# A change to a kernel

A Trainium2 kernel in Tile. Each change is traced through the code before it is run; then its result is given, and at the end why.

## The kernel

This version passes the check below. Parts that the changes do not touch are left out, as marked.

~~~python
import math
from contextlib import ExitStack
import numpy as np
import concourse.bass as bass
import concourse.tile as tile
from concourse import mybir
from concourse._compat import with_exitstack
F32 = mybir.dt.float32
I32 = mybir.dt.int32
AF = mybir.ActivationFunctionType
ALU = mybir.AluOpType
AX = mybir.AxisListType
P = 128
B, S, D = 4, 1024, 128
NH, HD = 16, 8
NE, FC = 8, 4
NT = S // P
HALF = 512
HIDC = 3
LN_EPS = 1e-5
GN_EPS = 1e-5 * 64
L2_EPS = 1e-6
STAGES = (
    "l0_ffn", "l0_attn", "l0_ffn",
    "l1_ffn", "l1_attn", "l1_ffn",
    "l2_ffn", "l2_attn", "l2_ffn",
    "l3_ffn", "l3_attn", "l3_ffn",
)
def _pack(items):
    cols = []
    for _, a in items:
        a = np.asarray(a)
        a = a.reshape(a.shape[0], -1)
        if a.shape[0] < P:
            a = np.concatenate([a, np.zeros((P - a.shape[0], a.shape[1]), a.dtype)], 0)
        cols.append(a)
    return np.ascontiguousarray(np.concatenate(cols, 1))
def _where(items):
    at, out = 0, {}
    for name, a in items:
        shape = np.shape(a)
        n = int(np.prod(shape[1:]))
        out[name] = (at, n, shape)
        at += n
    return out
def _constants():
    p = np.arange(P)
    f = np.float32
    n8, n16 = np.arange(8), np.arange(16)
    t = np.arange(P)
    c0 = [
        ("ident", np.eye(P, dtype=f)),
        ("mean", np.full((P, P), 1.0 / P, f)),
        ("sel8", np.broadcast_to(np.eye(8, dtype=f) / P, (P, 8, 8))),
        ("bsel8", np.repeat(np.eye(8, dtype=f)[:, :, None], P, 2)),
        ("rev", np.broadcast_to((8 - n8).astype(f), (P, 8))),
    ]
    d = (p % 32) - 1
    ok = (d >= 0) & (d < HD)
    dd = np.where(ok, d, 0)
    freqs = np.power(f(10000.0), -np.arange(0, HD, 2, dtype=f) / f(HD)).astype(f)
    angles = (np.arange(S, dtype=f)[:, None] * freqs).astype(f)
    sin, cos = np.sin(angles).astype(f), np.cos(angles).astype(f)
    sign = np.where(dd < HD // 2, -1.0, 1.0).astype(f)
    c1 = [
        ("cos", np.where(ok[:, None], cos.T[dd // 2], 0).astype(f)),
        ("sin", np.where(ok[:, None], sin.T[dd // 2] * sign[:, None], 0).astype(f)),
        ("ones", (p % 32 == 0).astype(f)[:, None]),
        (
            "sels",
            ((p % 32 == 0)[:, None, None] & (n16 == 4 * np.arange(4)[:, None] + p[:, None, None] // 32)).astype(f),
        ),
        ("bsels", (n16[:, None, None] == 4 * np.arange(4)[:, None] + p // 32).astype(f)),
    ]
    n = np.maximum(t[None, :] - p[:, None], 0)
    bits = ((n[:, None, :] >> np.arange(7)[:, None]) & 1).astype(f)
    c2 = [("bit", bits), ("nobit", 1 - bits), ("causal", (t[None, :] >= p[:, None]).astype(f))]
    h = p // HD
    c3 = [
        ("gmean", (h[:, None] == h[None, :]).astype(f) / HD),
        ("sely", (p == (h * HD)[:, None, None] + n8[:, None]).astype(f)),
        ("selg", (p == n8[:, None] * NH + h[:, None, None]).astype(f) / HD),
        ("bselg", (p[:, None, None] == n8[:, None] * NH + h).astype(f)),
    ]
    return {"c0": c0, "c1": c1, "c2": c2, "c3": c3}
def _col(v):
    return np.asarray(v).reshape(-1, 1)
def _moe_pack(w1, w2):
    w2 = w2.reshape(FC, P, NE, D).transpose(1, 2, 0, 3).reshape(P, NE, FC * D)
    return np.concatenate([w1, w2], 2)
def _packs(i):
    bc = np.broadcast_to
    l0m = [("w", _moe_pack(i["L0_ffn_w1"].transpose(2, 0, 1), i["L0_ffn_w2"].transpose(2, 0, 1)))]
    l0s = [
        ("rw", i["L0_ffn_router_w"].T),
        ("b1", i["L0_ffn_b1"].reshape(NE, FC, P).transpose(2, 0, 1)),
        ("b2", i["L0_ffn_b2"]),
    ]
    l0a = [
        ("wqkv", np.concatenate([i["L0_attn_Wq"].T, i["L0_attn_Wk"].T, i["L0_attn_Wv"].T], 1)),
        ("wfc", i["L0_attn_Wfc"].T),
    ]
    l1f = [
        ("wg", i["L1_ffn_w_gate"].T),
        ("wu", i["L1_ffn_w_up"].T),
        ("wd", i["L1_ffn_w_down"].T.reshape(HIDC, P, D).transpose(1, 0, 2)),
    ]
    w = i["L1_attn_w_qkv"]
    turned = [2 * d + 1 if d < HD // 2 else 2 * d - HD for d in range(HD)]
    def padded(w, order):
        out = np.zeros((P, 4, 4, 32), w.dtype)
        out[:, :, :, 1 : 1 + HD] = w.reshape(P, 4, 4, HD)[..., order]
        return out.reshape(P, 4, P)
    wo = np.zeros((4, 4, 32, D), w.dtype)
    wo[:, :, 1 : 1 + HD] = i["L1_attn_w_out"].reshape(4, 4, HD, D)
    straight = list(range(HD))
    l1a = [
        ("wq", padded(w[:, :D], straight)),
        ("wqt", padded(w[:, :D], turned)),
        ("wk", padded(w[:, D : 2 * D], straight)),
        ("wkt", padded(w[:, D : 2 * D], turned)),
        ("wv", w[:, 2 * D :]),
        ("wo", wo.reshape(4, P, D).transpose(1, 0, 2)),
        ("bo", _col(i["L1_attn_b_out"])),
    ]
    l2m = [("w", _moe_pack(i["L2_ffn_w1"].transpose(1, 0, 2), i["L2_ffn_w2"].transpose(1, 0, 2)))]
    l2s = [
        ("rw", i["L2_ffn_router_w"]),
        ("rb", bc(i["L2_ffn_router_b"], (P, NE))),
        ("b1", i["L2_ffn_b1"].reshape(NE, FC, P).transpose(2, 0, 1)),
        ("b2", i["L2_ffn_b2"]),
    ]
    l2a = [
        ("wq", i["L2_attn_Wq"].T),
        ("wkv", np.concatenate([i["L2_attn_Wk"].T, i["L2_attn_Wv"].T], 1)),
        ("bq", _col(i["L2_attn_bq"])),
        ("bk", _col(i["L2_attn_bk"])),
        ("bkv", bc(np.concatenate([i["L2_attn_bk"], i["L2_attn_bv"]]), (P, 2 * D))),
        ("gamma", bc(np.asarray(i["L2_attn_gamma"]).reshape(1, 1), (P, 1))),
    ]
    l3f = [
        ("wr", i["L3_ffn_W_r"].T),
        ("wk", i["L3_ffn_W_k"].T),
        ("wv", i["L3_ffn_W_v"].T),
        ("mur", _col(i["L3_ffn_mu_r"])),
        ("muk", _col(i["L3_ffn_mu_k"])),
    ]
    a = {k[8:]: v for k, v in i.items() if k.startswith("L3_attn_")}
    wv = a["W_v"].reshape(P, NH, HD).transpose(0, 2, 1)
    l3a = [
        ("maa", np.concatenate([_col(a["time_maa_" + x]) for x in "xwkvrg"], 1)),
        ("w1", a["time_maa_w1"]),
        ("w2", a["time_maa_w2"][:4].reshape(P, D)),
        ("w2l", a["time_maa_w2"][4]),
        ("td", _col(a["time_decay"])),
# ... lines 156 to 158 left out
        ("wr", a["W_r"]),
        ("wk", a["W_k"]),
        ("wv", bc(wv[..., None], (P, HD, NH, HD)).reshape(P, HD, P)),
        ("wg", a["W_g"]),
        ("wo", a["W_o"]),
        ("lng", _col(a["ln_gamma"])),
        ("lnb", _col(a["ln_beta"])),
    ]
    return {
        **_constants(),
        "l0m": l0m, "l0s": l0s, "l0a": l0a, "l1f": l1f, "l1a": l1a,
        "l2m": l2m, "l2s": l2s, "l2a": l2a, "l3f": l3f, "l3a": l3a,
    }
class Macaron:
    def __init__(self, ctx, tc, x, out, packs, where):
        self.tc, self.nc = tc, tc.nc
        self.x, self.out, self.packs, self.where = x, out, packs, where
        pool = lambda name, bufs, **k: ctx.enter_context(tc.tile_pool(name=name, bufs=bufs, **k))
        self.res = pool("res", 1)
        self.wpool = pool("weights", 1)
        self.lnp = pool("ln", 2)
        self.ps = pool("ps", 3, space=bass.MemoryType.PSUM)
        self.acc = pool("acc", 2, space=bass.MemoryType.PSUM)
        self.n = 0
    def name(self, s):
        self.n += 1
        return f"{s}_{self.n}"
    def t(self, pool, shape, tag, dtype=F32, **k):
        return pool.tile(shape, dtype, tag=tag, name=self.name(tag), **k)
    def big(self, shape=(P, S)):
        return self.t(self.ps, list(shape), "big")
    def bank(self, shape=(P, HALF)):
        return self.t(self.acc, list(shape), "bank")
    def mm(self, out, lhsT, rhs, start=True, stop=True):
        self.nc.tensor.matmul(out, lhsT, rhs, start=start, stop=stop)
    def proj(self, w, x, shape=(P, S)):
        o = self.big(shape)
        for h in range(2):
            c = slice(h * HALF, (h + 1) * HALF)
            self.mm(o[:, c], w, x[:, c])
        return o
    def load(self, name, pool=None, tag=None, pieces=1):
        src = self.packs[name]
        n = src.shape[1]
        sb = self.t(pool or self.wpool, [P, n], tag or name, dtype=src.dtype)
        step = n // pieces
        for i in range(pieces):
            c = slice(i * step, n if i == pieces - 1 else (i + 1) * step)
            (self.nc.sync if i % 2 == 0 else self.nc.gpsimd).dma_start(out=sb[:, c], in_=src[:, c])
        parts = {}
        for part, (at, size, shape) in self.where[name].items():
            v = sb[: shape[0], at : at + size]
            if len(shape) == 3:
                v = v.rearrange("p (a b) -> p a b", b=shape[2])
            parts[part] = v
        return parts
    def ln(self, b, pad=False):
        nc, c = self.nc, self.c0
        X = self.X[b]
        mean = self.proj(c["mean"], X)
        xc = self.t(self.lnp, [P, S], "xc")
        nc.vector.tensor_tensor(xc, X, mean, ALU.subtract)
        sq = self.t(self.lnp, [P, S], "sq", bufs=1)
        nc.scalar.activation(sq, xc, AF.Square)
        r = self.rstd(sq, c["sel8"], 8, self.eps_ln)
        bc = self.spread(r, c["bsel8"])
        xn = self.t(self.lnp, [P, S + 1], "xn")
        if pad:
            nc.gpsimd.memset(xn[:, 0:1], 0.0)
        nc.vector.tensor_tensor(xn[:, 1:], xc, bc, ALU.mult)
        return xn if pad else xn[:, 1:]
    def rstd(self, sq, sel, rows, eps):
        nc = self.nc
        var = self.bank((rows, P))
        for i in range(NT):
            self.mm(var, sel[:, i, :], sq[:, i * P : (i + 1) * P], start=i == 0, stop=i == NT - 1)
        std = self.t(self.lnp, [rows, P], f"std{rows}")
        nc.scalar.activation(std, var, AF.Sqrt, bias=eps[:rows])
        r = self.t(self.lnp, [rows, P], f"rstd{rows}")
        nc.vector.reciprocal(r, std)
        return r
    def spread(self, r, bsel):
        bc = self.big()
        for i in range(NT):
            self.mm(bc[:, i * P : (i + 1) * P], bsel[:, i, :], r)
        return bc
    def add_half(self, b, c, o):
        X = self.X[b]
        self.nc.vector.scalar_tensor_tensor(X[:, c], o, 0.5, X[:, c], ALU.mult, ALU.add)
    def gates(self, wp, m, xn):
# ... lines 249 to 254 left out
        big = lambda tag: self.t(wp, full, tag)
        small = lambda tag: self.t(wp, [P, NT, 1], tag)
        wide = lambda a: a.to_broadcast(full)
        L = big("g_l")
# ... lines 259 to 262 left out
        rev = wide(self.c0["rev"].unsqueeze(1))
        def top(L, n):
            top = small(f"g_m{n}")
            v.tensor_reduce(top, L, AX.X, ALU.max)
            at = big(f"g_a{n}")
            v.tensor_tensor(at, L, wide(top), ALU.is_equal)
            v.tensor_tensor(at, at, rev, ALU.mult)
            first = small(f"g_f{n}")
            v.tensor_reduce(first, at, AX.X, ALU.max)
            one = big(f"g_o{n}")
            v.tensor_tensor(one, at, wide(first), ALU.is_equal)
            return top, one
# ... lines 275 to 281 left out
        p1 = small("g_p1")
        v.tensor_scalar(p1, e, 1.0, None, ALU.add)
        v.reciprocal(p1, p1)
        p2 = small("g_p2")
# ... lines 286 to 296 left out
    def moe(self, w, m, func):
        nc = self.nc
        with self.tc.tile_pool(name=self.name("moe"), bufs=2) as wp:
# ... lines 300 to 306 left out
                    def down(e, hs):
                        for fc in range(FC):
                            self.mm(
                                o, w[:, e, HALF + fc * D : HALF + (fc + 1) * D], hs[:, fc, :],
                                start=False, stop=e == NE - 1 and fc == FC - 1,
                            )
# ... lines 313 to 339 left out
    def l0_attn(self, m):
        nc = self.nc
        scale = 1.0 / math.sqrt(HD)
        with self.tc.tile_pool(name=self.name("l0a"), bufs=3) as wp:
            for b in range(B):
                xn = self.ln(b)
                for half in range(2):
# ... lines 347 to 381 left out
                    nc.scalar.copy(oS, oT)
                    y = self.bank()
                    self.mm(y, m["wfc"], oS)
                    c = slice(half * HALF, (half + 1) * HALF)
                    nc.vector.tensor_tensor(self.X[b][:, c], self.X[b][:, c], y, ALU.add)
    def l1_weights(self):
        nc = self.nc
        with self.tc.tile_pool(name="l1int", bufs=1) as ip:
            raw = self.load("l1f", ip)
            out = {}
            for k, r in raw.items():
                out[k] = self.t(self.wpool, [P, HIDC, P], f"l1f_{k}")
                flat = r if len(r.shape) == 2 else r.rearrange("p a b -> p (a b)")
                nc.vector.tensor_scalar(
                    out[k].rearrange("p a b -> p (a b)"), flat, float(np.float32(1.0 / 127.0)), None, ALU.mult
                )
        return out
    def l1_ffn(self, m):
        nc = self.nc
        with self.tc.tile_pool(name=self.name("l1f"), bufs=2) as wp:
            for b in range(B):
                xn = self.ln(b)
                h = self.t(wp, [P, HIDC, S], "h")
                for i in range(HIDC):
                    g = self.proj(m["wg"][:, i, :], xn)
                    s = self.t(wp, [P, S], "s")
                    nc.scalar.activation(s, g, AF.Silu)
                    u = self.proj(m["wu"][:, i, :], xn)
                    nc.vector.tensor_tensor(h[:, i, :], s, u, ALU.mult)
                for half in range(2):
                    c = slice(half * HALF, (half + 1) * HALF)
                    o = self.bank()
                    for i in range(HIDC):
                        self.mm(o, m["wd"][:, i, :], h[:, i, c], start=i == 0, stop=i == HIDC - 1)
                    self.add_half(b, c, o)
    def l1_attn(self, m, c1):
        nc = self.nc
        scale = HD ** -0.5
        HR = HD + 1
        with self.tc.tile_pool(name="l1a", bufs=2) as wp:
            va = self.t(wp, [P, NT, NH, 32], "va", bufs=1)
            nc.gpsimd.memset(va, 0.0)
            nc.gpsimd.memset(va[:, :, :, 0:1], 1.0)
            tops = [self.t(wp, [P, NT, 4, 32], f"top{i}", bufs=1) for i in range(2)]
            for z in tops:
                nc.gpsimd.memset(z, 0.0)
            def rotated(w, wt, g4, xn, first, tag):
                a = self.proj(w[:, g4, :], xn)
                t1 = self.t(wp, [P, S], "rot1", bufs=1)
                nc.vector.tensor_tensor(t1, c1["cos"], a, ALU.mult)
                a = self.proj(wt[:, g4, :], xn)
                t2 = self.t(wp, [P, S], "rot2", bufs=1)
                nc.vector.tensor_tensor(t2, c1["sin"], a, ALU.mult)
                out = self.t(wp, [P, S], tag)
                if first:
                    nc.vector.scalar_tensor_tensor(out, t1, c1["ones"], t2, ALU.add, ALU.add)
                else:
                    nc.vector.tensor_tensor(out, t1, t2, ALU.add)
                return out
            def scores(b, g4, xn):
                q = rotated(m["wq"], m["wqt"], g4, xn, False, "q")
                k = rotated(m["wk"], m["wkt"], g4, xn, True, "k")
                top = tops[g4 % 2]
                for it in range(NT):
                    for pair in range(2):
                        heads = (2 * pair, 2 * pair + 1)
                        s = {g: self.big() for g in heads}
                        for h in range(2):
                            c = slice(h * HALF, (h + 1) * HALF)
                            for g in heads:
                                rows = slice(32 * g, 32 * g + HR)
                                self.mm(s[g][:, c], q[rows, it * P : (it + 1) * P], k[rows, c])
                        for g in heads:
                            nc.vector.tensor_reduce(top[:, it, g, 0:1], s[g], AX.X, ALU.max, negate=True)
                tp = self.big()
                for it in range(NT):
                    self.mm(tp[:, it * P : (it + 1) * P], top[:, it].rearrange("p g r -> p (g r)"), self.c0["ident"])
                qm = self.t(wp, [P, S], "qm")
                nc.vector.tensor_tensor(qm, q, tp, ALU.add)
                return qm, k
            def attend(g4, qm, k, on):
                for half in range(2):
                    c = slice(half * HALF, (half + 1) * HALF)
                    o = self.bank()
                    def values(jt, ps):
                        for pair in range(2):
                            for j in range(2):
                                g = 2 * pair + j
                                self.mm(
                                    o[32 * g : 32 * g + 32, :], va[:, jt, 4 * g4 + g, :], ps[pair][:, j, :],
                                    start=jt == 0, stop=jt == NT - 1,
                                )
                    pending = None
                    for jt in range(NT):
                        ps = []
                        for pair in range(2):
                            s = self.big((P, 2, HALF))
                            for j in range(2):
                                g = 2 * pair + j
                                rows = slice(32 * g, 32 * g + HR)
                                self.mm(s[:, j, :], k[rows, jt * P : (jt + 1) * P], qm[rows, c])
                            e = self.t(wp, [P, 2, HALF], "e", bufs=4)
                            nc.scalar.activation(e, s, AF.Exp, scale=scale)
                            ps.append(e)
                        if pending:
                            values(*pending)
                        pending = (jt, ps)
                    values(*pending)
                    os = self.t(wp, [P, HALF], "os")
                    nc.scalar.copy(os, o)
                    sums = self.bank((16, P))
                    for i in range(4):
                        self.mm(sums, c1["sels"][:, i, :], os[:, i * P : (i + 1) * P], start=i == 0, stop=i == 3)
                    r = self.t(wp, [16, P], "rs")
                    nc.vector.reciprocal(r, sums)
                    bc = self.bank()
                    for i in range(4):
                        self.mm(bc[:, i * P : (i + 1) * P], c1["bsels"][:, i, :], r)
                    nc.vector.tensor_tensor(on[:, g4, c], os, bc, ALU.mult)
            for b in range(B):
                xn = self.ln(b)
                for half in range(2):
                    vp = self.bank((P, 4, D))
                    for i in range(4):
                        at = (half * 4 + i) * P
                        self.mm(vp[:, i, :], xn[:, at : at + P], m["wv"])
                    for i in range(4):
                        nc.scalar.copy(
                            va[:, half * 4 + i, :, 1 : 1 + HD], vp[:, i, :].rearrange("p (h d) -> p h d", d=HD)
                        )
                on = self.t(wp, [P, 4, S], "on", bufs=1)
                for g4 in range(4):
                    attend(g4, *scores(b, g4, xn), on)
                for half in range(2):
                    c = slice(half * HALF, (half + 1) * HALF)
                    y = self.bank()
                    for g4 in range(4):
                        self.mm(y, m["wo"][:, g4, :], on[:, g4, c], start=g4 == 0, stop=g4 == 3)
                    X = self.X[b]
                    nc.vector.scalar_tensor_tensor(X[:, c], y, m["bo"], X[:, c], ALU.add, ALU.add)
    def l2_attn(self, m, c2):
        nc = self.nc
        v = nc.vector
        with self.tc.tile_pool(name="l2a", bufs=2) as wp:
            one = lambda shape, tag: self.t(wp, shape, tag, bufs=1)
            gp = one([P, 8], "gp")
            v.tensor_copy(gp[:, 0:1], m["gamma"])
            for i in range(7):
                v.tensor_tensor(gp[:, i + 1 : i + 2], gp[:, i : i + 1], gp[:, i : i + 1], ALU.mult)
            G = one([P, P], "G")
            v.tensor_copy(G, c2["causal"])
            for i in range(7):
                f = self.t(wp, [P, P], "Gf")
                v.scalar_tensor_tensor(f, c2["bit"][:, i, :], gp[:, i : i + 1], c2["nobit"][:, i, :], ALU.mult, ALU.add)
                v.tensor_tensor(G, G, f, ALU.mult)
            ones = one([P, P], "ones")
            nc.gpsimd.memset(ones, 1.0)
            rp = self.bank((P, P))
            self.mm(rp, ones[0:1, :], G[0:1, :])
            grow = one([P, 1, P], "grow")
            v.tensor_scalar(grow[:, 0, :], rp, m["gamma"], None, ALU.mult)
            for b in range(B):
                xn = self.ln(b)
                qp = self.proj(m["wq"], xn)
                q = self.t(wp, [P, NT, P], "q")
                nc.scalar.activation(q.rearrange("p c t -> p (c t)"), qp, AF.Relu, bias=m["bq"])
                kp = self.proj(m["wkv"][:, 0:D], xn)
                k = self.t(wp, [P, S], "k")
                nc.scalar.activation(k, kp, AF.Relu, bias=m["bk"])
                qs = self.t(wp, [P, NT, P], "qs")
                nc.vector.tensor_tensor(qs, q, grow.to_broadcast([P, NT, P]), ALU.mult)
                state = None
                y = self.t(wp, [P, S], "y")
                for i in range(NT):
                    c = slice(i * P, (i + 1) * P)
                    kvp = self.big((P, 2 * D))
                    self.mm(kvp, xn[:, c], m["wkv"])
                    kv = self.t(wp, [P, 3 * D], "kv", bufs=3)
                    v.tensor_tensor(kv[:, 0 : 2 * D], m["bkv"], kvp, ALU.add)
# ... lines 561 to 586 left out
    def l3_ffn(self, m):
        nc = self.nc
        with self.tc.tile_pool(name=self.name("l3f"), bufs=2) as wp:
# ... lines 590 to 596 left out
                def mixed(mu):
                    t = self.t(wp, [P, S], "mix")
                    nc.scalar.mul(t, xp, rest[mu])
                    nc.vector.scalar_tensor_tensor(t, x, m[mu], t, ALU.mult, ALU.add)
                    return t
# ... lines 602 to 613 left out
    def l3_attn(self, m, c3):
        nc = self.nc
        v = nc.vector
        with self.tc.tile_pool(name="l3a", bufs=2) as wp:
            for b in range(B):
# ... lines 619 to 629 left out
                def mixed(f):
                    rows = slice(32 * f, 32 * f + 32)
                    w, x_in = (m["w2"][rows, :], lo[rows, :]) if f < 4 else (m["w2l"], hi)
                    mp = self.proj(w, x_in)
                    t = self.t(wp, [P, S], "mix")
                    v.scalar_tensor_tensor(t, mp, m["maa"][:, f + 1 : f + 2], xx, ALU.add, ALU.mult)
                    nc.vector.tensor_tensor(t, t, x, ALU.add)
                    return t
# ... lines 638 to 643 left out
                k = one("k")
                nc.scalar.copy(k, self.proj(m["wk"], mixed(1)))
                r = one("r")
                nc.scalar.copy(r, self.proj(m["wr"], mixed(3)))
                g = one("g")
                nc.scalar.activation(g, self.proj(m["wg"], mixed(4)), AF.Silu)
                xv = mixed(2)
                acc = [self.bank() for _ in range(2)]
                for j in range(HD):
                    vp = self.proj(m["wv"][:, j, :], xv)
                    kv = self.t(wp, [P, S], "kv")
                    v.tensor_tensor(kv, k, vp, ALU.mult)
                    st = self.t(wp, [P, S + 1], "st")
                    nc.gpsimd.memset(st[:, 0:1], 0.0)
                    v.tensor_tensor_scan(st[:, 1:], wdec, kv, 0.0, ALU.mult, ALU.add)
                    v.scalar_tensor_tensor(kv, kv, m["u"], st[:, 0:S], ALU.mult, ALU.add)
                    z = self.t(wp, [P, S], "z")
                    nc.vector.tensor_tensor(z, kv, r, ALU.mult)
                    for h in range(2):
                        self.mm(
                            acc[h], c3["sely"][:, j, :], z[:, h * HALF : (h + 1) * HALF],
                            start=j == 0, stop=j == HD - 1,
                        )
                y = one("y")
                for h in range(2):
                    nc.scalar.copy(y[:, h * HALF : (h + 1) * HALF], acc[h])
                mu = self.proj(c3["gmean"], y)
                v.tensor_tensor(y, y, mu, ALU.subtract)
                sq = one("sq")
                nc.scalar.activation(sq, y, AF.Square)
                rs = self.rstd(sq, c3["selg"], P, self.eps_gn)
                bc = self.spread(rs, c3["bselg"])
                v.tensor_tensor(y, y, bc, ALU.mult)
                v.tensor_scalar(y, y, m["lng"], m["lnb"], ALU.mult, ALU.add)
                nc.vector.tensor_tensor(y, y, g, ALU.mult)
                o = self.proj(m["wo"], y)
                v.tensor_tensor(self.X[b], self.X[b], o, ALU.add)
    def moe_weights(self, name):
        w = self.load(name + "m", tag="moe_w", pieces=NE)["w"]
        return w, self.load(name + "s")
    def run(self, stages):
        nc = self.nc
        self.X = []
        self.c0 = self.load("c0")
        for b in range(B):
            X = self.t(self.res, [P, S], f"x{b}")
            nc.sync.dma_start(out=X, in_=self.x[:, b * S : (b + 1) * S])
            self.X.append(X)
        self.eps_ln = self.t(self.res, [P, 1], "eps_ln")
        nc.gpsimd.memset(self.eps_ln, LN_EPS)
        self.eps_gn = self.t(self.res, [P, 1], "eps_gn")
        nc.gpsimd.memset(self.eps_gn, GN_EPS)
        stage = {
            "l0_ffn": (lambda m: self.moe(*m, AF.Gelu), "l0"),
            "l0_attn": (self.l0_attn, "l0a"),
            "l1_ffn": (self.l1_ffn, "l1f"),
            "l1_attn": (self.l1_attn, "l1a", "c1"),
            "l2_ffn": (lambda m: self.moe(*m, AF.Relu), "l2"),
            "l2_attn": (self.l2_attn, "l2a", "c2"),
            "l3_ffn": (self.l3_ffn, "l3f"),
            "l3_attn": (self.l3_attn, "l3a", "c3"),
        }
        tags = {"l1a": "attn_w", "l3a": "attn_w", "c1": "attn_c", "c2": "attn_c", "c3": "attn_c"}
        have = {}
        def weights(name):
            if name not in have:
                if name in ("l0", "l2"):
                    have[name] = self.moe_weights(name)
                elif name == "l1f":
                    have[name] = self.l1_weights()
                else:
                    have[name] = self.load(name, tag=tags.get(name))
            return have[name]
        for n, name in enumerate(stages):
            for s in stages[n : n + 2]:
                for w in stage[s][1:]:
                    weights(w)
            stage[name][0](*[have[w] for w in stage[name][1:]])
        for b in range(B):
            nc.sync.dma_start(out=self.out[:, b * S : (b + 1) * S], in_=self.X[b])
@with_exitstack
def macaron_kernel(ctx: ExitStack, tc: tile.TileContext, x, out, packs, where, stages=STAGES):
    Macaron(ctx, tc, x, out, packs, where).run(stages)
def _build(inputs, stages=STAGES):
    import concourse.bacc as _bacc
    inputs = {k: np.asarray(v) for k, v in inputs.items()}
    nc = _bacc.Bacc("TRN2", target_bir_lowering=False, num_devices=1)
    arrays, packs, where = {}, {}, {}
    def given(name, a):
        arrays[name] = a
        return nc.dram_tensor(name, a.shape, mybir.dt.from_np(a.dtype), kind="ExternalInput").ap()
    x = given("in_x_dram", np.ascontiguousarray(inputs["L0_attn_x"].reshape(B * S, D).T))
    for name, items in _packs(inputs).items():
        packs[name] = given(f"in_{name}_dram", _pack(items))
        where[name] = _where(items)
    out = nc.dram_tensor("out_0_dram", (D, B * S), F32, kind="ExternalOutput").ap()
    with tile.TileContext(nc) as tc:
        macaron_kernel(tc, x, out, packs, where, stages)
    return nc, arrays
def kernel(**inputs):
    from concourse.bass_utils import run_bass_kernel_spmd as _run
    nc, arrays = _build(inputs)
    r = _run(nc, [arrays], core_ids=[0])
    got = r.results[0]["out_0_dram"]
    return np.ascontiguousarray(got.T).reshape(B, S, D)
~~~

## The check

Each version is built for the chip and then run in the instruction-level simulator with its race detector on. The run must end, and the outputs must be finite and agree with the reference within bounds. A version can fail by a data race, a semaphore race, a deadlock, NaN or inf, wrong values, a read of memory that it has not written, or a refusal by the build. The simulator fills memory that was never written with NaN and refuses most reads of bytes that still belong to an earlier tile. Tile gives a tile its slot at its first write; tiles of one tag take their slots in the order in which the code first writes them, while other ready work may be reordered; a deadlock over slots is found when the kernel is built.

## Change 1, to the kernel above

~~~diff
--- before.py
+++ after.py
@@ -55,17 +55,14 @@
         ("bsel8", np.repeat(np.eye(8, dtype=f)[:, :, None], P, 2)),
         ("rev", np.broadcast_to((8 - n8).astype(f), (P, 8))),
     ]
-    d = (p % 32) - 1
-    ok = (d >= 0) & (d < HD)
-    dd = np.where(ok, d, 0)
+    dd = p % HD
     freqs = np.power(f(10000.0), -np.arange(0, HD, 2, dtype=f) / f(HD)).astype(f)
     angles = (np.arange(S, dtype=f)[:, None] * freqs).astype(f)
     sin, cos = np.sin(angles).astype(f), np.cos(angles).astype(f)
     sign = np.where(dd < HD // 2, -1.0, 1.0).astype(f)
     c1 = [
-        ("cos", np.where(ok[:, None], cos.T[dd // 2], 0).astype(f)),
-        ("sin", np.where(ok[:, None], sin.T[dd // 2] * sign[:, None], 0).astype(f)),
-        ("ones", (p % 32 == 0).astype(f)[:, None]),
+        ("cos", cos.T[dd // 2]),
+        ("sin", sin.T[dd // 2] * sign[:, None]),
         (
             "sels",
             ((p % 32 == 0)[:, None, None] & (n16 == 4 * np.arange(4)[:, None] + p[:, None, None] // 32)).astype(f),
@@ -107,18 +104,15 @@
     ]
     w = i["L1_attn_w_qkv"]
     turned = [2 * d + 1 if d < HD // 2 else 2 * d - HD for d in range(HD)]
-    def padded(w, order):
-        out = np.zeros((P, 4, 4, 32), w.dtype)
-        out[:, :, :, 1 : 1 + HD] = w.reshape(P, 4, 4, HD)[..., order]
-        return out.reshape(P, 4, P)
+    heads = lambda w, order: w.reshape(P, NH, HD)[..., order].reshape(P, D)
     wo = np.zeros((4, 4, 32, D), w.dtype)
     wo[:, :, 1 : 1 + HD] = i["L1_attn_w_out"].reshape(4, 4, HD, D)
     straight = list(range(HD))
     l1a = [
-        ("wq", padded(w[:, :D], straight)),
-        ("wqt", padded(w[:, :D], turned)),
-        ("wk", padded(w[:, D : 2 * D], straight)),
-        ("wkt", padded(w[:, D : 2 * D], turned)),
+        ("wq", heads(w[:, :D], straight)),
+        ("wqt", heads(w[:, :D], turned)),
+        ("wk", heads(w[:, D : 2 * D], straight)),
+        ("wkt", heads(w[:, D : 2 * D], turned)),
         ("wv", w[:, 2 * D :]),
         ("wo", wo.reshape(4, P, D).transpose(1, 0, 2)),
         ("bo", _col(i["L1_attn_b_out"])),
@@ -177,14 +171,14 @@
         self.res = pool("res", 1)
         self.wpool = pool("weights", 1)
         self.lnp = pool("ln", 2)
-        self.ps = pool("ps", 3, space=bass.MemoryType.PSUM)
-        self.acc = pool("acc", 2, space=bass.MemoryType.PSUM)
         self.n = 0
     def name(self, s):
         self.n += 1
         return f"{s}_{self.n}"
     def t(self, pool, shape, tag, dtype=F32, **k):
         return pool.tile(shape, dtype, tag=tag, name=self.name(tag), **k)
+    def psum(self, name, bufs):
+        return self.tc.tile_pool(name=self.name(name), bufs=bufs, space=bass.MemoryType.PSUM, reuse_waits="tile")
     def big(self, shape=(P, S)):
         return self.t(self.ps, list(shape), "big")
     def bank(self, shape=(P, HALF)):
@@ -417,108 +411,176 @@
     def l1_attn(self, m, c1):
         nc = self.nc
         scale = HD ** -0.5
-        HR = HD + 1
-        with self.tc.tile_pool(name="l1a", bufs=2) as wp:
-            va = self.t(wp, [P, NT, NH, 32], "va", bufs=1)
-            nc.gpsimd.memset(va, 0.0)
-            nc.gpsimd.memset(va[:, :, :, 0:1], 1.0)
-            tops = [self.t(wp, [P, NT, 4, 32], f"top{i}", bufs=1) for i in range(2)]
-            for z in tops:
+        LEAD, RING = 11, 6
+        v = nc.vector
+        PE = mybir.EngineType.PE
+        with ExitStack() as ctx:
+            enter = ctx.enter_context
+            wp = enter(self.tc.tile_pool(name="l1a", bufs=2))
+            p1 = enter(self.psum("l1m", 2))
+            p2 = enter(self.psum("l1s", 3))
+            pa = enter(self.psum("l1o", 1))
+            enter(self.tc.manual_schedule(engines={PE}))
+            two = lambda shape=(P, S): self.t(p1, list(shape), "two")
+            ring = lambda tag, shape, n: [self.t(wp, shape, f"{tag}{i}", bufs=1) for i in range(n)]
+            qz, kz = ring("qz", [P, S], RING), ring("kz", [P, S], RING)
+            va = ring("va", [P, NT, 4, 32], RING)
+            tops = ring("top", [P, 4, 4, 32], 2)
+            for z in (*qz, *kz, *va, *tops):
                 nc.gpsimd.memset(z, 0.0)
-            def rotated(w, wt, g4, xn, first, tag):
-                a = self.proj(w[:, g4, :], xn)
-                t1 = self.t(wp, [P, S], "rot1", bufs=1)
-                nc.vector.tensor_tensor(t1, c1["cos"], a, ALU.mult)
-                a = self.proj(wt[:, g4, :], xn)
-                t2 = self.t(wp, [P, S], "rot2", bufs=1)
-                nc.vector.tensor_tensor(t2, c1["sin"], a, ALU.mult)
-                out = self.t(wp, [P, S], tag)
-                if first:
-                    nc.vector.scalar_tensor_tensor(out, t1, c1["ones"], t2, ALU.add, ALU.add)
-                else:
-                    nc.vector.tensor_tensor(out, t1, t2, ALU.add)
-                return out
-            def scores(b, g4, xn):
-                q = rotated(m["wq"], m["wqt"], g4, xn, False, "q")
-                k = rotated(m["wk"], m["wkt"], g4, xn, True, "k")
-                top = tops[g4 % 2]
-                for it in range(NT):
-                    for pair in range(2):
-                        heads = (2 * pair, 2 * pair + 1)
-                        s = {g: self.big() for g in heads}
-                        for h in range(2):
-                            c = slice(h * HALF, (h + 1) * HALF)
-                            for g in heads:
-                                rows = slice(32 * g, 32 * g + HR)
-                                self.mm(s[g][:, c], q[rows, it * P : (it + 1) * P], k[rows, c])
-                        for g in heads:
-                            nc.vector.tensor_reduce(top[:, it, g, 0:1], s[g], AX.X, ALU.max, negate=True)
-                tp = self.big()
-                for it in range(NT):
-                    self.mm(tp[:, it * P : (it + 1) * P], top[:, it].rearrange("p g r -> p (g r)"), self.c0["ident"])
-                qm = self.t(wp, [P, S], "qm")
-                nc.vector.tensor_tensor(qm, q, tp, ALU.add)
-                return qm, k
-            def attend(g4, qm, k, on):
-                for half in range(2):
-                    c = slice(half * HALF, (half + 1) * HALF)
-                    o = self.bank()
-                    def values(jt, ps):
-                        for pair in range(2):
-                            for j in range(2):
-                                g = 2 * pair + j
-                                self.mm(
-                                    o[32 * g : 32 * g + 32, :], va[:, jt, 4 * g4 + g, :], ps[pair][:, j, :],
-                                    start=jt == 0, stop=jt == NT - 1,
-                                )
-                    pending = None
-                    for jt in range(NT):
-                        ps = []
-                        for pair in range(2):
-                            s = self.big((P, 2, HALF))
-                            for j in range(2):
-                                g = 2 * pair + j
-                                rows = slice(32 * g, 32 * g + HR)
-                                self.mm(s[:, j, :], k[rows, jt * P : (jt + 1) * P], qm[rows, c])
-                            e = self.t(wp, [P, 2, HALF], "e", bufs=4)
-                            nc.scalar.activation(e, s, AF.Exp, scale=scale)
-                            ps.append(e)
-                        if pending:
-                            values(*pending)
-                        pending = (jt, ps)
-                    values(*pending)
-                    os = self.t(wp, [P, HALF], "os")
-                    nc.scalar.copy(os, o)
-                    sums = self.bank((16, P))
+            for z in va:
+                nc.gpsimd.memset(z[:, :, :, 0:1], 1.0)
+            for z in kz:
+                for g in range(4):
+                    nc.gpsimd.memset(z[32 * g : 32 * g + 1, :], 1.0)
+            xns, ons = {}, {}
+            def project(w, x):
+                o = two()
+                for h in range(2):
+                    self.mm(o[:, h * HALF : (h + 1) * HALF], w, x[:, h * HALF : (h + 1) * HALF])
+                return o
+            def prepare(b):
+                c, X = self.c0, self.X[b]
+                mean = project(c["mean"], X)
+                xc = self.t(self.lnp, [P, S], "xc")
+                v.tensor_tensor(xc, X, mean, ALU.subtract)
+                sq = self.t(self.lnp, [P, S], "sq", bufs=1)
+                nc.scalar.activation(sq, xc, AF.Square)
+                yield
+                yield
+                var = two((8, P))
+                for i in range(NT):
+                    self.mm(var, c["sel8"][:, i, :], sq[:, i * P : (i + 1) * P], start=i == 0, stop=i == NT - 1)
+                std = self.t(self.lnp, [8, P], "std8")
+                nc.scalar.activation(std, var, AF.Sqrt, bias=self.eps_ln[:8])
+                r = self.t(self.lnp, [8, P], "rstd8")
+                v.reciprocal(r, std)
+                yield
+                yield
+                bc = two()
+                for i in range(NT):
+                    self.mm(bc[:, i * P : (i + 1) * P], c["bsel8"][:, i, :], r)
+                xn = self.t(self.lnp, [P, S + 1], "xn")[:, 1:]
+                v.tensor_tensor(xn, xc, bc, ALU.mult)
+                yield
+                yield
+                for w, wt, to in ((m["wq"], m["wqt"], qz), (m["wk"], m["wkt"], kz)):
+                    t1 = self.t(wp, [P, S], "rot1", bufs=1)
+                    v.tensor_tensor(t1, c1["cos"], project(w, xn), ALU.mult)
+                    yield
+                    t2 = self.t(wp, [P, S], "rot2", bufs=1)
+                    v.tensor_tensor(t2, c1["sin"], project(wt, xn), ALU.mult)
+                    dense = self.t(wp, [P, S], "dense", bufs=1)
+                    nc.gpsimd.tensor_tensor(dense, t1, t2, ALU.add)
+                    for g in range(NH):
+                        z = to[(4 * b + g // 4) % RING]
+                        at = 32 * (g % 4) + 1
+                        nc.sync.dma_start(out=z[at : at + HD, :], in_=dense[g * HD : (g + 1) * HD, :])
+                    yield
+                vp = two((P, NT, D))
+                for i in range(NT):
+                    self.mm(vp[:, i, :], xn[:, i * P : (i + 1) * P], m["wv"])
+                for g4 in range(4):
+                    nc.scalar.copy(
+                        va[(4 * b + g4) % RING][:, :, :, 1 : 1 + HD],
+                        vp[:, :, 32 * g4 : 32 * g4 + 32].rearrange("p t (h d) -> p t h d", d=HD),
+                    )
+                yield
+            def greatest(unit, pair, nm):
+                n, (c, it, h) = unit // 16, (unit // 8, unit % 8 // 2, unit % 2)
+                at = (c % 2 * 4 + it) * P
+                s = two((P, 2, HALF))
+                for j in range(2):
+                    rows = slice(64 * pair + 32 * j, 64 * pair + 32 * j + 32)
+                    self.mm(s[:, j, :], qz[n % RING][rows, at : at + P], kz[n % RING][rows, h * HALF : (h + 1) * HALF])
+                v.tensor_reduce(nm[:, it, h, 2 * pair : 2 * pair + 2], s, AX.X, ALU.max, negate=True)
+            def shifted(chunk, nm, qm):
+                top = tops[chunk % 2]
+                v.tensor_tensor(top[:, :, :, 0], nm[:, :, 0, :], nm[:, :, 1, :], ALU.min)
+                yield
+                tp = two((P, HALF))
+                for i in range(4):
+                    nc.tensor.transpose(
+                        tp[:, i * P : (i + 1) * P], top[:, i].rearrange("p g r -> p (g r)"), self.c0["ident"]
+                    )
+                at = chunk % 2 * HALF
+                v.tensor_tensor(qm, qz[chunk // 2 % RING][:, at : at + HALF], tp, ALU.add)
+                yield
+            def scores(unit, pair, qm, es):
+                n, jt = unit // 16, unit % 8
+                for j in range(2):
+                    g = 2 * pair + j
+                    rows = slice(32 * g, 32 * g + 32)
+                    s = self.t(p2, [P, HALF], "s")
+                    self.mm(s, kz[n % RING][rows, jt * P : (jt + 1) * P], qm[rows, :])
+                    es[g] = self.t(wp, [P, HALF], "e", bufs=10)
+                    nc.scalar.activation(es[g], s, AF.Exp, scale=scale)
+            def values(unit, o, es):
+                n, jt = unit // 16, unit % 8
+                for g in range(4):
+                    self.mm(
+                        o[32 * g : 32 * g + 32, :], va[n % RING][:, jt, g, :], es[g], start=jt == 0, stop=jt == NT - 1
+                    )
+            def normalized(chunk, o):
+                n, c = chunk // 2, slice(chunk % 2 * HALF, (chunk % 2 + 1) * HALF)
+                b, g4 = n // 4, n % 4
+                os = self.t(wp, [P, HALF], "os")
+                nc.scalar.copy(os, o)
+                yield
+                sums = two((16, P))
+                for i in range(4):
+                    self.mm(sums, c1["sels"][:, i, :], os[:, i * P : (i + 1) * P], start=i == 0, stop=i == 3)
+                r = self.t(wp, [16, P], "rs")
+                v.reciprocal(r, sums)
+                yield
+                yield
+                bc = two((P, HALF))
+                for i in range(4):
+                    self.mm(bc[:, i * P : (i + 1) * P], c1["bsels"][:, i, :], r)
+                if b not in ons:
+                    ons[b] = self.t(wp, [P, 4, S], "on", bufs=1)
+                on = ons[b]
+                v.tensor_tensor(on[:, g4, c], os, bc, ALU.mult)
+                yield
+                if g4 == 3:
+                    yield
+                    y = two((P, HALF))
                     for i in range(4):
-                        self.mm(sums, c1["sels"][:, i, :], os[:, i * P : (i + 1) * P], start=i == 0, stop=i == 3)
-                    r = self.t(wp, [16, P], "rs")
-                    nc.vector.reciprocal(r, sums)
-                    bc = self.bank()
-                    for i in range(4):
-                        self.mm(bc[:, i * P : (i + 1) * P], c1["bsels"][:, i, :], r)
-                    nc.vector.tensor_tensor(on[:, g4, c], os, bc, ALU.mult)
-            for b in range(B):
-                xn = self.ln(b)
-                for half in range(2):
-                    vp = self.bank((P, 4, D))
-                    for i in range(4):
-                        at = (half * 4 + i) * P
-                        self.mm(vp[:, i, :], xn[:, at : at + P], m["wv"])
-                    for i in range(4):
-                        nc.scalar.copy(
-                            va[:, half * 4 + i, :, 1 : 1 + HD], vp[:, i, :].rearrange("p (h d) -> p h d", d=HD)
-                        )
-                on = self.t(wp, [P, 4, S], "on", bufs=1)
-                for g4 in range(4):
-                    attend(g4, *scores(b, g4, xn), on)
-                for half in range(2):
-                    c = slice(half * HALF, (half + 1) * HALF)
-                    y = self.bank()
-                    for g4 in range(4):
-                        self.mm(y, m["wo"][:, g4, :], on[:, g4, c], start=g4 == 0, stop=g4 == 3)
+                        self.mm(y, m["wo"][:, i, :], on[:, i, c], start=i == 0, stop=i == 3)
                     X = self.X[b]
-                    nc.vector.scalar_tensor_tensor(X[:, c], y, m["bo"], X[:, c], ALU.add, ALU.add)
+                    v.scalar_tensor_tensor(X[:, c], y, m["bo"], X[:, c], ALU.add, ALU.add)
+                    yield
+            for _ in prepare(0):
+                pass
+            units = B * 4 * 16
+            running, nms, qms, pending, o = [], {}, {}, None, None
+            for k in range(units + LEAD + 1):
+                first = k if k < units else None
+                second = k - LEAD if 0 <= k - LEAD < units else None
+                if k % 64 == 24 and k // 64 + 1 < B:
+                    running.append(prepare(k // 64 + 1))
+                if first is not None and first % 8 == 0:
+                    nms[first // 8] = self.t(wp, [P, 4, 2, 4], "nm", bufs=3)
+                    qms[first // 8] = self.t(wp, [P, HALF], "qm", bufs=3)
+                es = {}
+                for pair in range(2):
+                    if first is not None:
+                        greatest(first, pair, nms[first // 8])
+                    if second is not None:
+                        scores(second, 1 - pair, qms[second // 8], es)
+                if pending:
+                    at, then = pending
+                    if at % 8 == 0:
+                        o = self.t(pa, [P, HALF], "o")
+                    values(at, o, then)
+                    if at % 8 == 7:
+                        running.append(normalized(at // 8, o))
+                pending = (second, es) if second is not None else None
+                if first is not None and first % 8 == 7:
+                    running.append(shifted(first // 8, nms[first // 8], qms[first // 8]))
+                running = [r for r in running if next(r, self) is not self]
+            while running:
+                running = [r for r in running if next(r, self) is not self]
     def l2_attn(self, m, c2):
         nc = self.nc
         v = nc.vector
@@ -718,7 +780,12 @@
             for s in stages[n : n + 2]:
                 for w in stage[s][1:]:
                     weights(w)
-            stage[name][0](*[have[w] for w in stage[name][1:]])
+            run = lambda: stage[name][0](*[have[w] for w in stage[name][1:]])
+            if name == "l1_attn":
+                run()
+            else:
+                with self.psum("ps", 3) as self.ps, self.psum("acc", 2) as self.acc:
+                    run()
         for b in range(B):
             nc.sync.dma_start(out=self.out[:, b * S : (b + 1) * S], in_=self.X[b])
 @with_exitstack
~~~

### Trace

**1. Hunks in order.**
- `_constants`: `cos` and `sin` become dense over `p % HD`; `ones` leaves `c1`.
- `_packs`: `wq`, `wqt`, `wk`, `wkt` shrink from 512 to 128 columns each; `l1a` has 1153 columns.
- `__init__`: the global PSUM pools go; a helper `psum` is added with `reuse_waits="tile"`.
- `l1_attn`: PSUM pools `l1m` (tag `two`, 2), `l1s` (`s`, 3), `l1o` (`o`, 1). SBUF rings `qz`, `kz`, `va` of 6 and `top` of 2; tags `rot1`, `rot2`, `dense`, `e` (10), `os`, `rs`, `on`, `nm` (3), `qm` (3). SBUF-to-SBUF DMAs are new, and a loop over `k` drives generators.
- `run`: every other stage opens its own `ps` (3) and `acc` (2).

**2. Do the PSUM pools fit?** The largest `two` tile is `(P, S)` fp32, 4 KiB, two banks. In `l1_attn` that gives 2×2 + 3 + 1 = 8 banks. Other stages take 3×2 + 2 = 8, and their `with` closes before `l1_attn` opens its pools. `prepare` uses `project` and `two`, never the closed `self.ps`. Eight of eight banks are used.

**3. Are the new operands legal?** `nc.gpsimd.tensor_tensor(dense, t1, t2, ...)` has SBUF operands only. The `kz` memsets start at partitions 0, 32, 64 and 96. The DMAs read `dense` and write `z`, both SBUF. In `greatest`, the two row tiles write `s[:, 0, :]` and `s[:, 1, :]`, 2 KiB each, so separate banks. In `scores` each row tile has its own `s` tile. `values` writes four column tiles into separate quadrants of `o`, each with `start=jt == 0`. The transposes write fp32. Each vector operation has at most one PSUM input.

**4. Who writes the new tiles first?** `qz`, `kz`, `va` and `tops` are cleared whole by `nc.gpsimd.memset(z, 0.0)`. `nm` for chunk 0 is filled by units 0 to 7: `it` 0..3, `h` 0..1, both pairs, all 32 columns, before `shifted` reads it at k=7. The `min` of two negated maxima is the negated overall maximum; the transpose puts it in row 32g of `qm`, where `kz` holds 1.0. `xn[:, 0]` is never read. No unwritten bytes are read.

**5. Can slots deadlock?** Each `two` tile has its reader issued before the next `yield`. `e` gains four tiles per trip and `values` frees the previous four: 8 live of 10. `qm` of chunk c is written at k=8c+8 and last read at k=8c+18, within 3 slots. `o` of chunk 7 is copied at k=75, and `values(64)` follows at k=76. `on` of batch 0 is last read at k=80; batch 1 first writes it at k=86. No cycle appears.

**6. Does the ring of 6 protect batch 0?** `prepare(1)` is appended at `k % 64 == 24` and advances one `yield` per trip: k=24 mean, 26 variance, 28 `xn`, 30 `t1` for q, 31 DMAs into `qz`, 33 DMAs into `kz`, 34 copies into `va`. Its slots are `(4 * b + g // 4) % RING` = 4, 5, 0, 1. Slot 1 holds n=1, units 16 to 31 of batch 0.
- `shifted(3)` starts at k=31 and reads `qz[chunk // 2 % RING]` = `qz[1]` at k=32, after the DMA of k=31.
- `scores` runs `LEAD` = 11 behind: units 23 to 31 read `kz[1]` at k=34..42, after the DMA of k=33.
- `values` for units 23 to 31 reads `va[1]` at k=35..43, after the copy of k=34.

These are persistent tiles, and Tile orders accesses as traced, so the reads are ordered and see batch 1's group 3. For b=2 the slots are 2, 3, 4, 5 and slot 5 (n=5) is hit the same way; for b=3 they are 0, 1, 2, 3 and slot 3 (n=9) is hit. A run would give wrong values for three batches, or inf if the mismatched maximum lets `Exp` overflow; the input scale is not printed.

**7. Does SBUF hold the new pool?** Bytes per partition for `l1a`:
- `qz`, `kz`: 12 × 4096 = 49152
- `va`: 6 × (8·4·32·4 = 4096) = 24576
- `tops`: 2 × 2048 = 4096
- `rot1`, `rot2`, `dense`: 12288
- `e`: 10 × 2048 = 20480
- `os` 4096, `rs` 1024, `on` 16384
- `qm` 6144, `nm` 3 × 128 = 384

The sum is 138624 bytes, about 135 KiB. The old pool held `va` 16, `tops` 8, `rot1`/`rot2` 8, `q`, `k`, `qm` 24, `e` 16, `os` 4, `rs` 1, `on` 16, which is 93 KiB. The growth is 42 KiB.

**8. What stays resident beside it?** `res`, `weights` and `ln` are entered on the kernel's `ctx` and stay open. Only tags already used by this stage are counted here.
- `res`: 4 × 4096 = 16384, plus the two `eps` tiles.
- `ln`: `xc` 8192, `sq` 4096, `xn` 2 × 4100 = 8200, `std8` and `rstd8` 2048; total 22536.
- `weights`: `c0` 1352 × 4 = 5408; `moe_w` 8 × 1024 × 4 = 32768; `l0s` 672; `l0a` 2048; three `l1f_` tiles 4608; `attn_w` at least 4612; `attn_c` at least `c3`, 3200 × 4 = 12800; total 62916.

The resident floor is 101836 bytes. Part of `l3a` in `_packs` is left out, so `attn_w` is taken at its printed minimum. With step 7 the total is 240460 bytes, about 235 KiB. The Trainium skill, "SBUF — State Buffer", gives 224 KiB active per partition and about 208 KiB usable after the descriptor scratch. The total passes both figures, the lower by 27 KiB.

**9. Does that count agree with the passing version?** Old: `res` 16; `ln` 24 with `std128`/`rstd128`; `weights` about 72 with `attn_w` at 2689 × 4 = 10756 and the later tags `l2s`, `l2a`, `l3f`; `l1a` 93. In bytes: 16384 + 24584 + 73856 + 95232 = 210056 before padding, under about 208 KiB. The old version fits with under 3 KiB spare, so the count is consistent. The change saves at most 6144 bytes in `attn_w` against 43392 added, which leaves no room.

**10. Weighing.** Two faults follow from printed lines. The SBUF total of step 8 is met at build, on every schedule, before any instruction runs. The ring overwrite of step 6 would come second, as wrong values or possibly inf, and matters only if the allocator found the space. The verdict does not rest on what `reuse_waits` or `manual_schedule` do. The forecast is a refusal by the build for lack of SBUF space in pool `l1a`.

Verdict before the run: the build refuses it (chance of passing: 2 in 100).

### Result

The version was refused by the build.

~~~text
ValueError: Not enough space for pool "l1a" with 135.375 kb per partition, max_allocated=0 in MemoryType.SB. There was 97.59375 kb per partition left
  Pool allocated at kernel.py:419
  line 812, in kernel: nc, arrays = _build(inputs)
  line 808, in _build: macaron_kernel(tc, x, out, packs, where, stages)
~~~

## Trying a fix

Steps 7 and 8 found this: the message's 135.375 kb is step 7's 138624 bytes, against 97.59375 kb left, a shortfall of 37.78125 kb. Step 6's overwrite of `RING` slots would show next, so this repair takes a smaller pool and a later `prepare`.

~~~diff
--- before.py
+++ after.py
@@ -412,5 +412,5 @@
         nc = self.nc
         scale = HD ** -0.5
-        LEAD, RING = 11, 6
+        LEAD, RING = 11, 5
         v = nc.vector
         PE = mybir.EngineType.PE
@@ -434,5 +434,4 @@
                 for g in range(4):
                     nc.gpsimd.memset(z[32 * g : 32 * g + 1, :], 1.0)
-            xns, ons = {}, {}
             def project(w, x):
                 o = two()
@@ -471,10 +470,9 @@
                     t2 = self.t(wp, [P, S], "rot2", bufs=1)
                     v.tensor_tensor(t2, c1["sin"], project(wt, xn), ALU.mult)
-                    dense = self.t(wp, [P, S], "dense", bufs=1)
-                    nc.gpsimd.tensor_tensor(dense, t1, t2, ALU.add)
+                    nc.gpsimd.tensor_tensor(t1, t1, t2, ALU.add)
                     for g in range(NH):
                         z = to[(4 * b + g // 4) % RING]
                         at = 32 * (g % 4) + 1
-                        nc.sync.dma_start(out=z[at : at + HD, :], in_=dense[g * HD : (g + 1) * HD, :])
+                        nc.sync.dma_start(out=z[at : at + HD, :], in_=t1[g * HD : (g + 1) * HD, :])
                     yield
                 vp = two((P, NT, D))
@@ -514,5 +512,5 @@
                     s = self.t(p2, [P, HALF], "s")
                     self.mm(s, kz[n % RING][rows, jt * P : (jt + 1) * P], qm[rows, :])
-                    es[g] = self.t(wp, [P, HALF], "e", bufs=10)
+                    es[g] = self.t(wp, [P, HALF], "e", bufs=8)
                     nc.scalar.activation(es[g], s, AF.Exp, scale=scale)
             def values(unit, o, es):
@@ -538,17 +536,15 @@
                 for i in range(4):
                     self.mm(bc[:, i * P : (i + 1) * P], c1["bsels"][:, i, :], r)
-                if b not in ons:
-                    ons[b] = self.t(wp, [P, 4, S], "on", bufs=1)
-                on = ons[b]
-                v.tensor_tensor(on[:, g4, c], os, bc, ALU.mult)
-                yield
-                if g4 == 3:
-                    yield
-                    y = two((P, HALF))
-                    for i in range(4):
-                        self.mm(y, m["wo"][:, i, :], on[:, i, c], start=i == 0, stop=i == 3)
-                    X = self.X[b]
+                v.tensor_tensor(os, os, bc, ALU.mult)
+                yield
+                yield
+                y = two((P, HALF))
+                self.mm(y, m["wo"][:, g4, :], os)
+                X = self.X[b]
+                if g4 == 0:
                     v.scalar_tensor_tensor(X[:, c], y, m["bo"], X[:, c], ALU.add, ALU.add)
-                    yield
+                else:
+                    v.tensor_tensor(X[:, c], X[:, c], y, ALU.add)
+                yield
             for _ in prepare(0):
                 pass
@@ -558,9 +554,9 @@
                 first = k if k < units else None
                 second = k - LEAD if 0 <= k - LEAD < units else None
-                if k % 64 == 24 and k // 64 + 1 < B:
+                if k % 64 == 50 and k // 64 + 1 < B:
                     running.append(prepare(k // 64 + 1))
                 if first is not None and first % 8 == 0:
                     nms[first // 8] = self.t(wp, [P, 4, 2, 4], "nm", bufs=3)
-                    qms[first // 8] = self.t(wp, [P, HALF], "qm", bufs=3)
+                    qms[first // 8] = self.t(wp, [P, HALF], "qm", bufs=2)
                 es = {}
                 for pair in range(2):
~~~

Savings are 12 kb by `RING`, 16 by `on`, 4 by `dense`, 4 by `e` and 2 by `qm`: 97.375 kb remain, under 97.59375. `prepare(1)` now writes `kz` at k=59 and `va` at k=60, after the last `scores` (k=58) and `values` (k=59) of n=2 and before k=64. Each chunk adds its own projection to `X`. The risks are the thin margin, an unforeseen race, and a deadlock over the tighter tags, though the counts show no cycle. Chance of passing: 80 in 100.

The patched version passed the check.

The run confirms that the smaller pool fits and that the later `prepare` gives right values; it was not run on a chip. The patch cures the fault for the check. The ring shift was not tested alone. It gives up a ring slot, two spare `e` tiles, the third `qm`, `dense` and the PSUM sum over `g4`. Only 0.21875 kb is spare; `nm` could drop to `bufs=2`.

## Why change 1 failed

The build refuses a pool that asks for more than the open pools leave; that rule comes from the message. Before the change `l1a` took 95232 bytes beside the same `res` and `ln` and a `weights` pool that was no smaller, and fitted.

The trace's second fault was never run alone. Its rule: a persistent tile has no slot release, so a refill must be traced after the slot's last reader. The old code took a fresh `q` and `k` tile for each group and traced each `va` refill after the previous batch.

On a chip. The build refuses this version, so no program exists and nothing reaches a chip.

The trace in hindsight. Steps 7 and 8 decided it: a lower bound on the resident pools already broke the limit. The message puts the shortfall at 38688 bytes, above the about 27,500 of that bound.

Step 8 is false in "`attn_w` is taken at its printed minimum" (4612). The printed `l3a` parts `maa`, `w2`, `td`, `wv`, `lng`, `lnb` alone give 1161 columns, 4644 bytes.

Step 9's 73856 rests on `l3f` shapes that are not printed; with three 128-column matrices in `l3f` the same tags sum to 73880. Step 6 recounts correctly, but no run had the early `prepare` in a pool that fits. The patched version leaves the eight banks and `manual_schedule` of the change as they were, and passed with them.

To carry over. When a change adds rings or raises `bufs` in a stage's SBUF pool, sum that pool in bytes per partition and add every pool that is open at the same time, idle weight tags included, before tracing the schedule. When persistent tiles are reused as a ring, count the last reader of each slot against its next refill, and recount when the ring's length or the refill's place changes.
